# A change to a kernel

A Trainium2 kernel in raw Bass. Each change is traced through the code before it is run; then its result is given, and at the end why.

## The inputs

From the reference program:

~~~python
kernel_name = 'mk_xattn_ffn_d1_seqx_r8_ee8f6a'
~~~

The reference program's inputs, by name, type and shape:

~~~text
x: float32 [4, 256, 128]
ctx_1024: float32 [4, 256, 128]
L0_xattn_Wq: float32 [128, 128]
L0_xattn_bq: float32 [128]
L0_xattn_Wk: float32 [128, 128]
L0_xattn_bk: float32 [128]
L0_xattn_Wv: float32 [128, 128]
L0_xattn_bv: float32 [128]
L0_xattn_Er: float32 [256, 8]
L0_ffn_gate: float32 [128, 8]
L0_ffn_W1: float32 [8, 128, 256]
L0_ffn_b1: float32 [8, 256]
L0_ffn_W2: float32 [8, 256, 128]
L0_ffn_b2: float32 [8, 128]
~~~

## The kernel

This version passes the check below. Parts that the changes do not touch are left out, as marked.

~~~python
from contextlib import ExitStack
import numpy as np
from concourse import mybir
F32 = mybir.dt.float32
BF16 = mybir.dt.bfloat16
ALU = mybir.AluOpType
ACT = mybir.ActivationFunctionType
AX = mybir.AxisListType
B, S, D, H, DH = 4, 256, 128, 16, 8
E, HID = 8, 256
P = 128
TILES = B * S // P
ROWS = 8
GROUPS = 4
BLOCK = ROWS * GROUPS
BLOCKS = B * S // BLOCK
PER_BATCH = S // BLOCK
PER_TILE = P // BLOCK
CHUNKS = 2 * E
HALF = H // 2
HP = HALF * DH
MASK_W = 2 * BLOCK - ROWS
MASKED = -1e30
EPS = 1e-5
SCALE = float(DH) ** -0.5
TIE = 1.2e-38
HT_BUFS = 3
def shape_constants():
    part = np.arange(P)
    row_mask = (part[:, None] % ROWS == np.arange(ROWS)).astype(np.float32)
    head_mask = (part[:, None] // DH == np.arange(H)).astype(np.float32)
    mask_rows = (np.arange(ROWS)[:, None] == np.tile(np.arange(ROWS), H)).astype(np.float32)
    after = np.arange(MASK_W)[None, :] - (BLOCK - ROWS) > np.arange(ROWS)[:, None]
    mask = np.concatenate([mask_rows, np.where(after, MASKED, 0.0).astype(np.float32)], axis=1)
    i, j = np.meshgrid(np.arange(E), np.arange(E), indexing="ij")
    tie = np.broadcast_to(np.where(j < i, TIE, 0.0).astype(np.float32).reshape(1, E * E), (P, E * E))
    wide = np.concatenate([np.eye(P, dtype=np.float32), row_mask, head_mask, tie], axis=1)
    return {"const_wide": np.ascontiguousarray(wide), "const_mask": mask}
def window(k, g):
    return GROUPS * BLOCK * k * (k + 1) // 2 + g * BLOCK * (k + 1)
WINDOWS = window(PER_BATCH, 0)
def er_windows(er):
    padded = [np.pad(er.T, ((0, 0), (r, BLOCK - r))) for r in range(ROWS)]
    shifted = np.concatenate(padded)
    cuts = []
    for k in range(PER_BATCH):
        for g in range(GROUPS):
            row0 = BLOCK * k + ROWS * g
            cuts.append(shifted[:, S - 1 - row0:S - 1 - row0 + BLOCK * (k + 1)])
    return np.ascontiguousarray(np.concatenate(cuts, axis=1))
MIXED = [0, 7, 1, 6, 2, 5, 3, 4]
ORDER = [(b, k) for b in range(B) for k in MIXED]
TILE_OF = [2 * b + k // PER_TILE for b, k in ORDER]
FIRST_BLOCK = [TILE_OF.index(u) for u in range(TILES)]
LAST_BLOCK = [max(n for n in range(BLOCKS) if TILE_OF[n] == u) for u in range(TILES)]
JOBS = [[2 * b, 2 * b + 1] for b in range(B)]
def units_of(n):
    keys = BLOCK * (ORDER[n][1] + 1)
    return [(c, c * P, min(P, keys - c * P)) for c in range((keys + P - 1) // P)]
def together(n):
    return {0: 4, 1: 2}.get(ORDER[n][1], 1)
def pitch(n):
    return BLOCK * (ORDER[n][1] + 1) if together(n) > 1 else S
LAG = 2
FFN_AFTER = [8 * b + 11 + 2 * LAG for b in range(B - 2)]
TURN_AT = {n: [] for n in range(BLOCKS)}
TURN_IN_FFN = {n: [] for n in FFN_AFTER + [BLOCKS - 1]}
for _n in range(BLOCKS):
    _in = [f for f in TURN_IN_FFN if _n <= f < _n + LAG]
    (TURN_IN_FFN[_in[0]] if _in else TURN_AT[_n + LAG]).append(_n)
UNITS_BEFORE = [0]
for _n in range(BLOCKS):
    UNITS_BEFORE.append(UNITS_BEFORE[-1] + len(units_of(_n)))
KV, LN_T, Q, Q_T, ROWS_0, ROWS_1, ROWS_2, ROWS_3 = range(8)
VALUES_T, LN2_T, GATE = range(3)
VW = 32
WARM = (9, 2, 2, 0, 0, 0, 6)
PREP_AT = [[(n // PER_BATCH + 1, n % PER_BATCH)] if n // PER_BATCH + 1 < B else [] for n in range(BLOCKS)]
VALUES_AT = {PER_BATCH * (_u // 2) + PER_BATCH - 1 + _u % 2 + LAG: _u for _u in range(TILES - 2)}
TILE_AT = [[] for n in range(BLOCKS)]
for _j in range(B - 1):
    for _i, _job_step in enumerate([(_j, VALUES_T, 2 * _j), (_j, VALUES_T, 2 * _j + 1), (_j, LN2_T, None),
                                    (_j, GATE, None)]):
        TILE_AT[PER_BATCH * (_j + 1) + LAG + _i].append(_job_step)
def done_count(b, step):
    return 8 * b + 1 + (step if b or step >= ROWS_0 else (LN_T, Q, Q_T, KV).index(step))
def copied_count(b, step):
    return done_count(b, step) - 4 * b
def tile_count(j, step, u=None):
    before = sum(len(tiles) + 2 for tiles in JOBS[:j])
    return before + (JOBS[j].index(u) + 1 if step == VALUES_T else len(JOBS[j]) + step)
def build(nc, t):
    ctx = ExitStack()
    with ctx:
        def sb(name, shape, dt=F32):
            return ctx.enter_context(nc.sbuf_tensor(name, shape, dt))
        def ps(name, shape, dt=F32):
            return ctx.enter_context(nc.psum_tensor(name, shape, dt))
        def sem(name):
            return ctx.enter_context(nc.semaphore(name))
# ... lines 101 to 139 left out
        attn = sb("attn", [P, H, DH])
        x1 = sb("x1", [P, TILES, D])
        stats2 = sb("stats2", [P, 2, 6])
        mean_var2 = sb("mean_var2", [P, 2, 2])
# ... lines 144 to 170 left out
        def prep_bank(b, step):
            if b:
                return prep_ps
            return {KV: tile_ps, LN_T: prep_ps, Q: pt[0], Q_T: pt[1],
                    ROWS_0: sc[1][:, 0:2, :].rearrange("p g n -> p (g n)"),
                    ROWS_1: sc[1][:, 2:4, :].rearrange("p g n -> p (g n)"),
                    ROWS_2: tile_ps, ROWS_3: pt[1]}[step]
        def expand_operands(s, half):
            shape = [P, HALF, ROWS, DH]
            q = q_sb[:, s, half * HP:(half + 1) * HP].rearrange("p (h d) -> p h d", d=DH)
            return (q_expand[:, s, :, 1 - half, :].rearrange("p h (r d) -> p h r d", r=ROWS),
                    q.unsqueeze(2).to_broadcast(shape), row_mask.unsqueeze(1).unsqueeze(3).to_broadcast(shape))
        def heads_operands(b, s, half, g0, g1):
            rows = slice(HP * half, HP * (half + 1))
            shape = [HP, g1 - g0, HALF, ROWS]
            q = qT[rows, s, ROWS * g0:ROWS * g1].rearrange("p (g r) -> p g r", r=ROWS)
            mask = head_mask[rows, HALF * half:HALF * (half + 1)]
            return (q_mix[rows, b % 2, s, half, g0:g1, :, :], q.unsqueeze(2).to_broadcast(shape),
                    mask.unsqueeze(1).unsqueeze(3).to_broadcast(shape))
        def rows_operands(b, i, half):
            rows = slice(HP * (1 - half), HP * (2 - half))
            src = prep_bank(b, ROWS_0 + i)[rows, :].rearrange("p (h g r) -> p g h r", h=4, r=ROWS)
            h0 = 4 * (i % 2)
            return q_mix[rows, b % 2, i // 2, half, :, h0:h0 + 4, :], src
        def spread_operands(b, k, half):
            keys = BLOCK * (k + 1)
            rows = slice(HP * half, HP * (half + 1))
            out = windows[rows, half, window(k, 0):window(k + 1, 0)].rearrange("p (g n) -> p g n", g=GROUPS)
            return out, kT[rows, b, 0:keys].unsqueeze(1).to_broadcast([HP, GROUPS, keys])
        x_loaded = sem("x_loaded")
        rest_loaded = sem("rest_loaded")
        const_loaded = sem("const_loaded")
        er_loaded = sem("er_loaded")
        er7_loaded = sem("er7_loaded")
        er_rest_loaded = sem("er_rest_loaded")
        mask_loaded = sem("mask_loaded")
        wqkv_loaded = sem("wqkv_loaded")
        ctx_loaded = sem("ctx_loaded")
        bias_loaded = sem("bias_loaded")
        ffn_loaded = sem("ffn_loaded")
        stored = sem("stored")
        zeroed = sem("zeroed")
        filled = sem("filled")
        bq_ready = sem("bq_ready")
        var_ready = sem("var_ready")
        rstd_ready = sem("rstd_ready")
        xn_ready = sem("xn_ready")
        prep_done = sem("prep_done")
        prep_copied = sem("prep_copied")
        rows_copied = sem("rows_copied")
        expanded0 = sem("expanded0")
        expanded = sem("expanded")
        mask_ready = sem("mask_ready")
        first_spread = sem("first_spread")
        half_spread = sem("half_spread")
        spread = sem("spread")
        spread0 = sem("spread0")
        k0_copied = sem("k0_copied")
        odd_copied = sem("odd_copied")
        heads0_ready = sem("heads0_ready")
        first_half_ready = sem("first_half_ready")
        heads_ready = sem("heads_ready")
        scores_done = sem("scores_done")
        max_ready = sem("max_ready")
        exp_done = sem("exp_done")
        turned = sem("turned")
        turned_copied = sem("turned_copied")
        pv_done = sem("pv_done")
        pv_copied = sem("pv_copied")
        pv_used = sem("pv_used")
        var2_ready = sem("var2_ready")
        rstd2_ready = sem("rstd2_ready")
        xn2_ready = sem("xn2_ready")
        tile_done = sem("tile_done")
        tile_copied = sem("tile_copied")
        top_ready = sem("top_ready")
        gate_exp_ready = sem("gate_exp_ready")
        gates_ready = sem("gates_ready")
        h_done = sem("h_done")
        relu_done = sem("relu_done")
        expert_done = sem("expert_done")
        added = sem("added")
        dve_chain = sem("dve_chain")
        block = ctx.enter_context(nc.Block())
        @block.sync
        def _(sp):
            x_in = t["x"].rearrange("b (s p) d -> p (b s) d", p=P)
            out = t["out"].rearrange("b (s p) d -> p (b s) d", p=P)
            sp.dma_start(x_sb[:, 0:2, :], x_in[:, 0:2, :]).then_inc(x_loaded, 16)
            sp.dma_start(wqkv[:, :], t["wqkv"]).then_inc(wqkv_loaded, 16)
            for done, k0, k1 in ((er_loaded, 0, 1), (er7_loaded, 7, 8), (er_rest_loaded, 1, 7)):
                c0, c1 = window(k0, 0), window(k1, 0)
                sp.dma_start(windows[HP:P, 0, c0:c1], t["er"][:, c0:c1]).then_inc(done, 16)
                sp.dma_start(windows[0:HP, 1, c0:c1], t["er"][:, c0:c1]).then_inc(done, 16)
            sp.dma_start(x_sb[:, 2:TILES, :], x_in[:, 2:TILES, :]).then_inc(rest_loaded, 16)
            sp.dma_start(ctxT[:, S:B * S], t["ctxT"][:, S:B * S]).then_inc(rest_loaded, 16)
            sp.dma_start(w1[:, :, :], t["w1"].rearrange("e d h -> d e h")).then_inc(ffn_loaded, 16)
            sp.dma_start(w2[:, :, :], t["w2"].rearrange("e (c p) d -> p (e c) d", p=P)).then_inc(ffn_loaded, 16)
            sp.dma_start(b1_col[:, :], t["b1T"]).then_inc(ffn_loaded, 16)
            sp.dma_start(b2_all[:, :, :].rearrange("p e d -> p (e d)"), t["b2"].partition_broadcast(P)
                         ).then_inc(ffn_loaded, 16)
            sp.dma_start(gate_sb[:, :], t["gate"]).then_inc(ffn_loaded, 16)
            for b in range(B):
                sp.wait_ge(added, E * (b + 1))
                sp.dma_start(out[:, 2 * b:2 * b + 2, :], x1[:, 2 * b:2 * b + 2, :]).then_inc(stored, 16)
            sp.wait_ge(stored, 16 * B)
        @block.gpsimd
        def _(pool):
            pool.memset(zeros[:, :], 0.0).then_inc(zeroed, 1)
            pool.memset(minus_half[:, :], -0.5).then_inc(filled, 1)
            pool.memset(v_one[:, :, :, DH:DH + 1], 1.0).then_inc(filled, 1)
            pool.memset(v_one[:, :, :, DH + 1:VW], 0.0).then_inc(filled, 1)
            pool.wait_ge(filled, 3)
            pool.wait_ge(var_ready, 1)
            pool.tensor_tensor(rstd[:, 0:2], var_eps[:, 0:2], minus_half[:, 0:2], ALU.pow).then_inc(rstd_ready, 1)
            pool.memset(probsT[:, 0, :, :], 0.0).then_inc(filled, 1)
            pool.memset(probsT[:, 2, :, :], 0.0).then_inc(filled, 1)
            def expand(u):
                s = u % 2
                if s == 0 or u == 1:
                    pool.wait_ge(prep_copied, copied_count(u // 2, Q))
                if u >= 2:
                    pool.wait_ge(prep_done, 8 * (u // 2 - 1) + (ROWS_1 if s == 0 else ROWS_3) + 1)
                for half in range(2):
                    last = pool.tensor_tensor(*expand_operands(s, half), ALU.mult)
                last.then_inc(expanded, 1)
            def heads(b, s):
                pool.wait_ge(prep_copied, copied_count(b, Q_T))
                tiles = 2 * b + s
                pool.tensor_tensor(*heads_operands(b, s, 0, 0, P // ROWS), ALU.mult).then_inc(first_half_ready, 1)
                pool.wait_ge(first_half_ready, tiles)
                pool.tensor_tensor(*heads_operands(b, s, 1, 0, P // ROWS), ALU.mult).then_inc(heads_ready, 1)
                pool.wait_ge(heads_ready, tiles)
            def spread_keys(b, i):
                k = ORDER[PER_BATCH * b + i][1]
                count = PER_BATCH * (b - 1) + i + 1
                pool.wait_ge(prep_copied, copied_count(b, KV))
                pool.wait_ge(scores_done, count)
                pool.tensor_copy(*spread_operands(b, k, 0)).then_inc(half_spread, 1)
                pool.wait_ge(half_spread, count)
                pool.tensor_copy(*spread_operands(b, k, 1)).then_inc(spread, 1)
                pool.wait_ge(spread, count)
            def power(j):
                pool.wait_ge(var2_ready, j + 1)
                w = len(JOBS[j])
                pool.tensor_tensor(rstd2[:, 0:w], var_eps2[:, 0:w], minus_half[:, 0:w], ALU.pow
                                   ).then_inc(rstd2_ready, 1)
            pool.wait_ge(const_loaded, 16)
            expand(1)
            heads(0, 1)
            pool.wait_ge(var_ready, 2)
            pool.tensor_tensor(rstd[:, 2:TILES], var_eps[:, 2:TILES], minus_half[:, 2:TILES], ALU.pow
                               ).then_inc(rstd_ready, 1)
            for b in range(1, B):
                spread_keys(b, 0)
                if b >= 2:
                    power(b - 2)
                expand(2 * b)
                spread_keys(b, 1)
                heads(b, 0)
                expand(2 * b + 1)
                spread_keys(b, 2)
                heads(b, 1)
                for i in range(3, PER_BATCH):
                    spread_keys(b, i)
            power(B - 2)
            power(B - 1)
        @block.tensor
        def _(pe):
            def prep(b, step):
                out_ps = prep_bank(b, step)
                if step == KV:
                    pe.wait_ge(ctx_loaded, 16)
                    pe.wait_ge(wqkv_loaded, 16)
                    if b > 1:
                        pe.wait_ge(rows_copied, 4 * b)
                    if b > 0:
                        pe.wait_ge(rest_loaded, 32)
                    pe.matmul(out_ps[:, 0:S], wkT[:, :], ctxT[:, b * S:(b + 1) * S], start=True, stop=True)
                    for s in range(2):
                        out = out_ps[:, S + s * P:S + (s + 1) * P]
                        mm = pe.matmul(out, ctxT[:, b * S + s * P:b * S + (s + 1) * P], wvT[:, :],
                                       start=True, stop=True)
                elif step == LN_T:
                    if b > 0:
                        pe.wait_ge(prep_copied, copied_count(b, KV))
                    else:
                        pe.wait_ge(const_loaded, 16)
                    pe.wait_ge(xn_ready, 2 * b + 2)
                    for s in range(2):
                        mm = pe.transpose(out_ps[:, s * P:(s + 1) * P], xn[:, 2 * b + s, :], ident)
                elif step == Q:
                    pe.wait_ge(prep_copied, copied_count(b, LN_T))
                    pe.wait_ge(wqkv_loaded, 16)
                    for s in range(2):
                        out = out_ps[:, s * P:(s + 1) * P]
                        mm = pe.matmul(out, xnT[:, s * P:(s + 1) * P], wqT[:, :], start=True, stop=True)
                elif step == Q_T:
                    pe.wait_ge(prep_copied, copied_count(b, Q))
                    for s in range(2):
                        mm = pe.transpose(out_ps[:, s * P:(s + 1) * P], q_sb[:, s, :], ident)
                else:
                    i = step - ROWS_0
                    s = i // 2
                    if b > 0 and i > 0:
                        pe.wait_ge(rows_copied, 4 * b + i)
                    elif b > 0:
                        pe.wait_ge(prep_copied, copied_count(b, Q_T))
                    elif i > 1:
                        pe.wait_ge(prep_copied, copied_count(0, KV))
                    if b == 0 and s == 0:
                        pe.wait_ge(expanded0, 1)
                    else:
                        pe.wait_ge(expanded, 2 * b + s)
                    for j in range(4):
                        pair = q_expand[:, s, 4 * (i % 2) + j, :, :].rearrange("p a c -> p (a c)")
                        mm = pe.transpose(out_ps[:, j * P:(j + 1) * P], pair, ident)
                mm.then_inc(prep_done, 1)
            def scores(n):
                b, k = ORDER[n]
                s = k // PER_TILE
                if n == FIRST_BLOCK[2 * b + s]:
                    pe.wait_ge(rows_copied, 4 * b + 2 * s + 2)
                    if b:
                        pe.wait_ge(prep_copied, copied_count(b, KV))
                    else:
                        pe.wait_ge(k0_copied, 1)
                    if n == 0:
                        pe.wait_ge(odd_copied, 1)
                        pe.wait_ge(heads0_ready, 1)
                    else:
                        pe.wait_ge(heads_ready, 2 * b + s)
                if n == 0:
                    pe.wait_ge(er_loaded, 32)
                    pe.wait_ge(mask_ready, 1)
                    pe.wait_ge(first_spread, 1)
                elif b == 0:
                    if n == 1:
                        pe.wait_ge(odd_copied, 3)
                        pe.wait_ge(heads0_ready, 2)
                        pe.wait_ge(er7_loaded, 32)
                    elif n == 2:
                        pe.wait_ge(er_rest_loaded, 32)
                    pe.wait_ge(spread0, n)
                else:
                    pe.wait_ge(spread, n - PER_BATCH + 1)
                if n >= 2:
                    pe.wait_ge(exp_done, n - 1)
                if n - 1 in FFN_AFTER:
                    pe.wait_ge(relu_done, E * (FFN_AFTER.index(n - 1) + 1))
                if n - 2 in FFN_AFTER:
                    pe.wait_ge(added, E * (FFN_AFTER.index(n - 2) + 1))
                keys = BLOCK * (k + 1)
                for g in range(GROUPS):
                    row0 = BLOCK * k + ROWS * g
                    group = (row0 - P * s) // ROWS
                    for half in range(2):
                        pe.matmul(sc[n % 2][HP * half:HP * (half + 1), g, 0:keys],
                                  q_mix[:, b % 2, s, half, group, :, :].rearrange("p h r -> p (h r)"),
                                  windows[:, half, window(k, g):window(k, g) + keys],
                                  start=True, stop=False, tile_position=(0, HP * half), skip_group_check=True)
                    shift = P + BLOCK - ROWS - ROWS * g
                    mm = pe.matmul(sc[n % 2][:, g, keys - BLOCK:keys], mask_bf[:, 0:P],
                                   mask_bf[:, shift:shift + BLOCK], start=False, stop=True, skip_group_check=True)
                mm.then_inc(scores_done, 1)
            def turn(n):
                pe.wait_ge(exp_done, n + 1)
                for c, key0, keys in units_of(n):
                    unit = UNITS_BEFORE[n] + c
                    if unit >= 2:
                        pe.wait_ge(turned_copied, unit - 1)
                    elif unit == 1:
                        pe.wait_ge(rows_copied, 4)
                        pe.wait_ge(odd_copied, 3)
                    m = together(n)
                    for i in range(GROUPS // m):
                        mm = pe.transpose(pt[unit % 2][0:m * keys, i * P:(i + 1) * P],
                                          probs[:, n % 3, m * i * pitch(n) + key0:m * i * pitch(n) + key0 + m * keys],
                                          ident)
                    mm.then_inc(turned, 1)
            def values(u):
                b, s = divmod(u, 2)
                pe.wait_ge(turned_copied, UNITS_BEFORE[LAST_BLOCK[u] + 1])
                if u == 0:
                    pe.wait_ge(filled, 5)
                elif s == 0:
                    pe.wait_ge(tile_copied, 2 * b)
                else:
                    pe.wait_ge(pv_copied, u)
                pe.wait_ge(prep_copied, copied_count(b, KV))
                for m in range(H // 4):
                    for c in range(s + 1):
                        for q in range(4):
                            mm = pe.matmul(tile_ps[VW * q:VW * (q + 1), P * m:P * (m + 1)],
                                           v_one[:, 2 * b + c, 4 * m + q, :], probsT[:, s + c, 4 * m + q, :],
                                           start=(c == 0), stop=(c == s), tile_position=(0, VW * q))
                mm.then_inc(pv_done, 1)
            def tile(j, step, u):
                last = JOBS[j][-1]
                if step == VALUES_T:
# ... lines 471 to 473 left out
                    for m in range(H // 4):
                        mm = pe.transpose(tile_ps[:, P * m:P * (m + 1)], pv_sb[:, u % 2, m, :], ident)
                elif step == LN2_T:
                    pe.wait_ge(pv_used, last + 1)
                    pe.wait_ge(xn2_ready, j + 1)
                    for i in range(len(JOBS[j])):
                        mm = pe.transpose(tile_ps[:, P * i:P * (i + 1)], xn2[:, i, :], ident)
                elif step == GATE:
                    pe.wait_ge(tile_copied, 2 * j + 1)
                    pe.wait_ge(ffn_loaded, 80)
# ... lines 484 to 487 left out
            def hidden(b, e):
                i = E * b + e
                if e == 0:
                    pe.wait_ge(tile_copied, 2 * b + 1)
                    pe.wait_ge(exp_done, FFN_AFTER[b] if b < len(FFN_AFTER) else BLOCKS - 1)
                if i >= 2:
                    pe.wait_ge(relu_done, i - 1)
                tok = xn2T[:, 2 * b:2 * b + 2, :].rearrange("p t n -> p (t n)")
                for c in range(2):
                    mm = pe.matmul(h_ps[i % 2][:, c, :], w1[:, e, P * c:P * (c + 1)], tok, start=True, stop=True)
                mm.then_inc(h_done, 1)
            def expert(b, e):
                i = E * b + e
                pe.wait_ge(relu_done, i + 1)
                if e == 0:
                    pe.wait_ge(exp_done, min(FFN_AFTER[b] + 1 if b < len(FFN_AFTER) else BLOCKS, BLOCKS))
                if i >= 2:
                    pe.wait_ge(added, i - 1)
                for s in range(2):
                    for c in range(2):
                        mm = pe.matmul(o_ps[i % 2][:, s, :], hT[:, i % HT_BUFS, c, s * P:(s + 1) * P],
                                       w2[:, 2 * e + c, :], start=(c == 0), stop=(c == 1))
                mm.then_inc(expert_done, 1)
            def ffn(b, n):
                hidden(b, 0)
                hidden(b, 1)
                for m in TURN_IN_FFN[n]:
                    turn(m)
                expert(b, 0)
                for e in range(1, E):
                    if e + 1 < E:
                        hidden(b, e + 1)
                    expert(b, e)
            def keep_clock(count):
                for _ in range(count):
                    pe.matmul(sc[0][:, 0:2, :].rearrange("p g n -> p (g n)"), zeros[:, 0:P], zeros[:, P:],
                              start=True, stop=True)
            pe.wait_ge(zeroed, 1)
            keep_clock(WARM[0])
            for i, step in enumerate((LN_T, Q, Q_T, KV, ROWS_0, ROWS_1)):
                prep(0, step)
                keep_clock(WARM[1 + i])
            for n in range(BLOCKS):
                scores(n)
                if n == 0:
# ... lines 533 to 547 left out
                for j, step, u in TILE_AT[n]:
                    if n in VALUES_AT:
                        tile(j, step, u)
                if n in FFN_AFTER:
                    ffn(FFN_AFTER.index(n), n)
            b, j = B - 2, B - 1
            hidden(b, 0)
            for n in TURN_IN_FFN[BLOCKS - 1][:-1]:
                turn(n)
            values(TILES - 2)
            hidden(b, 1)
            turn(BLOCKS - 1)
            expert(b, 0)
            values(TILES - 1)
# ... lines 562 to 586 left out
        def _(act):
# ... lines 588 to 592 left out
            def rows_out(b, i):
                act.wait_ge(prep_done, done_count(b, ROWS_0 + i))
                out, src = rows_operands(b, i, 0)
                last = act.activation(out, src, ACT.Copy)
                if b or i == 0:
                    out, src = rows_operands(b, i, 1)
                    last = act.activation(out, src, ACT.Copy)
                last.then_inc(rows_copied, 1)
            def exponents(n):
                act.wait_ge(max_ready, n + 1)
                if n >= 3:
                    act.wait_ge(turned, UNITS_BEFORE[n - 2])
                keys = BLOCK * (ORDER[n][1] + 1)
                for g in range(GROUPS):
                    if g == 2 and VALUES_AT.get(n, 0) % 2:
                        values_out(VALUES_AT[n])
                    last = act.activation(probs[:, n % 3, g * pitch(n):g * pitch(n) + keys], sc[n % 2][:, g, 0:keys], ACT.Exp,
                                          bias=neg_max[:, n % 4, g:g + 1])
                last.then_inc(exp_done, 1)
            def values_out(u):
                act.wait_ge(pv_done, u + 1)
                act.activation(pv_sb[:, u % 2, :, :].rearrange("p m n -> p (m n)"), tile_ps[:, :], ACT.Copy
                               ).then_inc(pv_copied, 1)
            def gate_exponents(j):
                act.wait_ge(top_ready, j + 1)
                for i in range(len(JOBS[j])):
                    last = act.activation(gate_exp[:, i, :], logits[:, i, :], ACT.Exp, bias=neg_top[:, i:i + 1],
                                          accum_out=gate_sum[:, i:i + 1])
                last.then_inc(gate_exp_ready, 1)
            def relu(b, e):
                i = E * b + e
                act.wait_ge(h_done, i + 1)
                if i >= HT_BUFS:
                    act.wait_ge(expert_done, i - HT_BUFS + 1)
                if i == 0:
                    act.wait_ge(ffn_loaded, 80)
                for c in range(2):
                    last = act.activation(hT[:, i % HT_BUFS, c, :], h_ps[i % 2][:, c, :], ACT.Relu,
                                          bias=b1_col[:, 2 * e + c:2 * e + c + 1])
                last.then_inc(relu_done, 1)
            act.wait_ge(prep_done, done_count(0, KV))
            act.activation(kT[:, 0, :], prep_bank(0, KV)[:, 0:S], ACT.Identity, bias=bk_col
                           ).then_inc(k0_copied, 1)
            act.wait_ge(k0_copied, 1)
            for half in range(2):
                last = act.activation(*spread_operands(0, ORDER[0][1], half), ACT.Copy)
            last.then_inc(first_spread, 1)
            rows_out(0, 0)
            rows_out(0, 1)
            for n in range(BLOCKS):
                exponents(n)
                if VALUES_AT.get(n, 1) % 2 == 0:
                    values_out(VALUES_AT[n])
                if n == 0:
                    rows_out(0, 2)
                    rows_out(0, 3)
                if n in FFN_AFTER:
                    relu(FFN_AFTER.index(n), 0)
                for b, step in PREP_AT[n]:
                    if step >= ROWS_0:
                        rows_out(b, step - ROWS_0)
                for j, step, u in TILE_AT[n]:
                    if step == GATE:
                        gate_exponents(j)
                if n in FFN_AFTER:
                    for e in range(1, E):
                        relu(FFN_AFTER.index(n), e)
            b = B - 2
            relu(b, 0)
            values_out(TILES - 2)
            relu(b, 1)
            values_out(TILES - 1)
            for e in range(2, 7):
                relu(b, e)
            gate_exponents(B - 1)
            for e in range(7, E):
                relu(b, e)
            for e in range(E):
                relu(b + 1, e)
        @block.vector
        def _(dve):
            chain = [0]
            def link(ins):
                chain[0] += 1
                ins.then_inc(dve_chain, 1)
                dve.wait_ge(dve_chain, chain[0])
            def prep_out(b, step):
                dve.wait_ge(prep_done, done_count(b, step))
                src = prep_bank(b, step)
                if step == LN_T:
                    dve.tensor_copy(xnT[:, :], src[:, 0:S]).then_inc(prep_copied, 1)
                elif step == KV:
                    if b:
                        dve.tensor_scalar(kT[:, b, :], src[:, 0:S], bk_col, None, ALU.add)
                    bv = bv_all.rearrange("p (h d) -> p h d", h=H).unsqueeze(1).to_broadcast([P, 2, H, DH])
                    dve.tensor_tensor(v_one[:, 2 * b:2 * b + 2, :, 0:DH],
                                      src[:, S:2 * S].rearrange("p (s h d) -> p s h d", s=2, h=H),
                                      bv, ALU.add).then_inc(prep_copied, 1)
                elif step == Q:
                    dve.scalar_tensor_tensor(out=q_sb[:, :, :], in0=src[:, 0:S].rearrange("p (s d) -> p s d", s=2),
                                             scalar=SCALE, in1=bq_scaled[:, :].unsqueeze(1).to_broadcast([P, 2, D]),
                                             op0=ALU.mult, op1=ALU.add).then_inc(prep_copied, 1)
                elif step == Q_T:
                    if b:
                        dve.wait_ge(heads_ready, 2 * b - 1)
                    dve.tensor_copy(qT[:, :, :].rearrange("p s n -> p (s n)"), src[:, 0:S]
                                    ).then_inc(prep_copied, 1)
            def expand0():
                dve.wait_ge(prep_copied, copied_count(0, Q))
                for half in range(2):
                    last = dve.tensor_tensor(*expand_operands(0, half), ALU.mult)
                last.then_inc(expanded0, 1)
            def odd_rows(i):
                dve.wait_ge(prep_done, done_count(0, ROWS_0 + i))
                dve.tensor_copy(*rows_operands(0, i, 1)).then_inc(odd_copied, 1)
            def heads0(g0, g1):
                dve.wait_ge(prep_copied, copied_count(0, Q_T))
                for half in range(2):
                    last = dve.tensor_tensor(*heads_operands(0, 0, half, g0, g1), ALU.mult)
                last.then_inc(heads0_ready, 1)
            def spread_keys0(k):
                for half in range(2):
                    last = dve.tensor_copy(*spread_operands(0, k, half))
                last.then_inc(spread0, 1)
            def maxima(n):
                dve.wait_ge(scores_done, n + 1)
                keys = BLOCK * (ORDER[n][1] + 1)
                dve.tensor_reduce(neg_max[:, n % 4, :], sc[n % 2][:, :, 0:keys], AX.X, ALU.max,
                                  negate=True).then_inc(max_ready, 1)
            def turned_out(n):
                k = ORDER[n][1]
                u = TILE_OF[n]
                if u >= 2 and n == FIRST_BLOCK[u]:
                    dve.wait_ge(pv_done, u - 1)
                q0 = BLOCK * (k % PER_TILE)
                for c, key0, keys in units_of(n):
                    unit = UNITS_BEFORE[n] + c
                    dve.wait_ge(turned, unit + 1)
                    if n == 0:
                        dve.wait_ge(filled, 5)
                    m = together(n)
                    dst = probsT[0:keys, k // PER_TILE + c, :, q0:q0 + BLOCK].rearrange("p h (g r) -> p g h r", r=ROWS)
                    for j in range(m):
                        src = pt[unit % 2][j * keys:(j + 1) * keys, 0:GROUPS // m * P]
                        last = dve.tensor_copy(dst[:, j::m, :, :], src.rearrange("p (g h r) -> p g h r", h=H, r=ROWS))
                    last.then_inc(turned_copied, 1)
            def residual(j, u):
                i = JOBS[j].index(u)
                pv = tile_ps[:, :].rearrange("p (h c) -> p h c", h=H)
                link(dve.reciprocal(inv_sum[:, :], pv[:, :, DH]))
                dve.tensor_tensor(attn[:, :, :], pv[:, :, 0:DH],
                                  inv_sum[:, :].unsqueeze(2).to_broadcast([P, H, DH]), ALU.mult).then_inc(pv_used, 1)
                dve.wait_ge(pv_used, u + 1)
                link(dve.tensor_tensor(x1[:, u, :], attn[:, :, :].rearrange("p h d -> p (h d)"), x_sb[:, u, :],
                                       ALU.add))
                link(dve.bn_stats(stats2[:, i, :], x1[:, u, :]))
                link(dve.bn_aggr(mean_var2[:, i, :], stats2[:, i, :]))
                if u == JOBS[j][-1]:
                    dve.tensor_scalar(var_eps2[:, 0:i + 1], mean_var2[:, 0:i + 1, 1], EPS, None, ALU.add
                                      ).then_inc(var2_ready, 1)
            def norm2(j):
                dve.wait_ge(rstd2_ready, j + 1)
                if j:
                    dve.wait_ge(tile_done, tile_count(j - 1, LN2_T))
                for i, u in enumerate(JOBS[j]):
                    last = dve.tensor_scalar(xn2[:, i, :], x1[:, u, :], mean_var2[:, i, 0:1], rstd2[:, i:i + 1],
                                             ALU.subtract, ALU.mult)
                last.then_inc(xn2_ready, 1)
            def tile_out(j, step, u):
                dve.wait_ge(tile_done, tile_count(j, step, u))
                u0, w = JOBS[j][0], len(JOBS[j])
                if step == VALUES_T:
                    residual(j, u)
                elif step == LN2_T:
                    dve.tensor_copy(xn2T[:, u0:u0 + w, :].rearrange("p t n -> p (t n)"), tile_ps[:, 0:w * P]
                                    ).then_inc(tile_copied, 1)
                elif step == GATE:
                    dve.tensor_copy(logits[:, 0:w, :].rearrange("p t e -> p (t e)"), tile_ps[:, 0:w * E]
                                    ).then_inc(tile_copied, 1)
# ... lines 772 to 799 left out
            def add_expert(b, e):
                i = E * b + e
                if e == 0:
                    dve.wait_ge(gates_ready, b + 1)
                else:
                    dve.wait_ge(added, i)
                tiles = (2 * b, 2 * b + 1)
                for u in tiles:
                    last = dve.scalar_tensor_tensor(out=x1[:, u, :], in0=b2_all[:, e, :],
                                                    scalar=gates[:, u, e:e + 1], in1=x1[:, u, :],
                                                    op0=ALU.mult, op1=ALU.add)
                link(last)
                dve.wait_ge(expert_done, i + 1)
                for s, u in enumerate(tiles):
                    last = dve.scalar_tensor_tensor(out=x1[:, u, :], in0=o_ps[i % 2][:, s, :],
                                                    scalar=gates[:, u, e:e + 1], in1=x1[:, u, :],
                                                    op0=ALU.mult, op1=ALU.add)
                last.then_inc(added, 1)
            def variances(u0, u1):
                for u in range(u0, u1):
                    ins = dve.bn_stats(stats[:, u, :], x_sb[:, u, :])
                link(ins)
                for u in range(u0, u1):
                    ins = dve.bn_aggr(mean_var[:, u, :], stats[:, u, :])
                link(ins)
                dve.tensor_scalar(var_eps[:, u0:u1], mean_var[:, u0:u1, 1], EPS, None, ALU.add
                                  ).then_inc(var_ready, 1)
            def norm1(u0, u1):
                for u in range(u0, u1):
                    dve.tensor_scalar(xn[:, u, :], x_sb[:, u, :], mean_var[:, u, 0:1], rstd[:, u:u + 1],
                                      ALU.subtract, ALU.mult).then_inc(xn_ready, 1)
            dve.wait_ge(x_loaded, 16)
            variances(0, 2)
            dve.wait_ge(rstd_ready, 1)
            norm1(0, 2)
            dve.wait_ge(bias_loaded, 16)
            dve.tensor_scalar(bq_scaled[:, :], bq_all, SCALE, None, ALU.mult).then_inc(bq_ready, 1)
            prep_out(0, LN_T)
            dve.wait_ge(bq_ready, 1)
            prep_out(0, Q)
            dve.wait_ge(const_loaded, 16)
            expand0()
            dve.wait_ge(mask_loaded, 16)
            dve.tensor_copy(mask_bf[:, :], mask_sb[:, :]).then_inc(mask_ready, 1)
            prep_out(0, Q_T)
            heads0(0, GROUPS)
            odd_rows(1)
            dve.wait_ge(k0_copied, 1)
            prep_out(0, KV)
            spread_keys0(ORDER[1][1])
            heads0(GROUPS, P // ROWS)
            for n in range(BLOCKS):
                maxima(n)
                if 1 <= n < PER_BATCH - 1:
                    spread_keys0(ORDER[n + 1][1])
                if n == 0:
                    odd_rows(2)
                    odd_rows(3)
                    dve.wait_ge(rest_loaded, 32)
                    variances(2, TILES)
                if n % PER_BATCH == PER_BATCH - 2 and n // PER_BATCH + 2 < B:
                    norm1(2 * (n // PER_BATCH + 2), 2 * (n // PER_BATCH + 3))
                for b, step in PREP_AT[n]:
                    if step < ROWS_0:
                        prep_out(b, step)
                if n == 0:
                    dve.wait_ge(rstd_ready, 2)
                    norm1(2, 4)
                for j, step, u in TILE_AT[n]:
                    if n not in VALUES_AT:
                        tile_out(j, step, u)
                for m in TURN_AT[n]:
                    turned_out(m)
                for j, step, u in TILE_AT[n]:
                    if n in VALUES_AT:
                        tile_out(j, step, u)
                    elif step == VALUES_T:
                        norm2(j)
                    elif step == GATE:
                        pick(j)
                if n in FFN_AFTER:
                    b = FFN_AFTER.index(n)
                    for m in TURN_IN_FFN[n]:
                        turned_out(m)
                    add_expert(b, 0)
                    for e in range(1, E):
                        add_expert(b, e)
            b, j = B - 2, B - 1
            for n in TURN_IN_FFN[BLOCKS - 1]:
                turned_out(n)
            add_expert(b, 0)
            add_expert(b, 1)
            tile_out(j, VALUES_T, TILES - 2)
            add_expert(b, 2)
            tile_out(j, VALUES_T, TILES - 1)
            add_expert(b, 3)
            norm2(j)
            add_expert(b, 4)
            tile_out(j, LN2_T, None)
            add_expert(b, 5)
            tile_out(j, GATE, None)
            add_expert(b, 6)
            pick(j)
            add_expert(b, 7)
# ... lines 904 to 906 left out
def kernel(x, ctx_1024, L0_xattn_Wq, L0_xattn_bq, L0_xattn_Wk, L0_xattn_bk, L0_xattn_Wv, L0_xattn_bv,
# ... lines 908 to 926 left out
    t = {k: nc.dram_tensor("in_" + k, v.shape, mybir.dt.from_np(v.dtype), kind="ExternalInput").ap()
         for k, v in arrays.items()}
    t["out"] = nc.dram_tensor("out", (B, S, D), F32, kind="ExternalOutput").ap()
# ... lines 930 to 933 left out
~~~

## The check

Each version is built for the chip and then run in the instruction-level simulator with its race detector on. The run must end, and the outputs must be finite and agree with the reference within bounds. A version can fail by a data race, a semaphore race, a deadlock, NaN or inf, wrong values, a read of memory that it has not written, or a refusal by the build. The simulator fills memory that was never written with NaN and refuses most reads of bytes that still belong to an earlier tile. The race detector takes semaphore waits and drains, with what follows from them, as order. Queue order serves between TensorE's matmuls and transposes, except in the row-tile case below; on another engine it does not order a compute instruction's write after an earlier compute instruction's read, whatever the distance. It also counts as data races, when nothing orders them, two engines on one PSUM bank and 32-partition quadrant, reads included; two matmuls from different row tiles of one tiling mode into one bank and quadrant; and two Pool instructions in which different Q7 cores both read or both write the same 16 partitions, the cores being counted from each operand's start partition. A wait on an engine's compute instruction covers its earlier compute instructions. Most reads of SBUF or PSUM bytes last written under another tensor's name are refused, padding included.

## Change 1, to the kernel above

~~~diff
--- before.py
+++ after.py
@@ -222,9 +222,7 @@
         expanded = sem("expanded")
         mask_ready = sem("mask_ready")
         first_spread = sem("first_spread")
-        half_spread = sem("half_spread")
-        spread = sem("spread")
-        spread0 = sem("spread0")
+        spread = [sem(f"spread_{k}") for k in range(PER_BATCH)]
         k0_copied = sem("k0_copied")
         odd_copied = sem("odd_copied")
         heads0_ready = sem("heads0_ready")
@@ -264,15 +262,31 @@
                 sp.dma_start(windows[0:HP, 1, c0:c1], t["er"][:, c0:c1]).then_inc(done, 16)
             sp.dma_start(x_sb[:, 2:TILES, :], x_in[:, 2:TILES, :]).then_inc(rest_loaded, 16)
             sp.dma_start(ctxT[:, S:B * S], t["ctxT"][:, S:B * S]).then_inc(rest_loaded, 16)
+            def spread_keys(b, k):
+                for half in range(2):
+                    sp.dma_start(*spread_operands(b, k, half)).then_inc(spread[k], 16)
+            def store(b):
+                sp.wait_ge(added, E * (b + 1))
+                sp.dma_start(out[:, 2 * b:2 * b + 2, :], x1[:, 2 * b:2 * b + 2, :]).then_inc(stored, 16)
+            sp.wait_ge(k0_copied, 1)
+            for _, k in ORDER[1:PER_BATCH]:
+                spread_keys(0, k)
             sp.dma_start(w1[:, :, :], t["w1"].rearrange("e d h -> d e h")).then_inc(ffn_loaded, 16)
             sp.dma_start(w2[:, :, :], t["w2"].rearrange("e (c p) d -> p (e c) d", p=P)).then_inc(ffn_loaded, 16)
             sp.dma_start(b1_col[:, :], t["b1T"]).then_inc(ffn_loaded, 16)
             sp.dma_start(b2_all[:, :, :].rearrange("p e d -> p (e d)"), t["b2"].partition_broadcast(P)
                          ).then_inc(ffn_loaded, 16)
             sp.dma_start(gate_sb[:, :], t["gate"]).then_inc(ffn_loaded, 16)
-            for b in range(B):
-                sp.wait_ge(added, E * (b + 1))
-                sp.dma_start(out[:, 2 * b:2 * b + 2, :], x1[:, 2 * b:2 * b + 2, :]).then_inc(stored, 16)
+            for n in range(BLOCKS - PER_BATCH):
+                b, k = ORDER[n + PER_BATCH]
+                sp.wait_ge(scores_done, n + 1)
+                if n % PER_BATCH == 0:
+                    sp.wait_ge(prep_copied, copied_count(b, KV))
+                spread_keys(b, k)
+                if n - 1 in FFN_AFTER:
+                    store(FFN_AFTER.index(n - 1))
+            for b in range(sum(at + 1 < BLOCKS - PER_BATCH for at in FFN_AFTER), B):
+                store(b)
             sp.wait_ge(stored, 16 * B)
         @block.gpsimd
         def _(pool):
@@ -301,15 +315,6 @@
                 pool.wait_ge(first_half_ready, tiles)
                 pool.tensor_tensor(*heads_operands(b, s, 1, 0, P // ROWS), ALU.mult).then_inc(heads_ready, 1)
                 pool.wait_ge(heads_ready, tiles)
-            def spread_keys(b, i):
-                k = ORDER[PER_BATCH * b + i][1]
-                count = PER_BATCH * (b - 1) + i + 1
-                pool.wait_ge(prep_copied, copied_count(b, KV))
-                pool.wait_ge(scores_done, count)
-                pool.tensor_copy(*spread_operands(b, k, 0)).then_inc(half_spread, 1)
-                pool.wait_ge(half_spread, count)
-                pool.tensor_copy(*spread_operands(b, k, 1)).then_inc(spread, 1)
-                pool.wait_ge(spread, count)
             def power(j):
                 pool.wait_ge(var2_ready, j + 1)
                 w = len(JOBS[j])
@@ -322,17 +327,12 @@
             pool.tensor_tensor(rstd[:, 2:TILES], var_eps[:, 2:TILES], minus_half[:, 2:TILES], ALU.pow
                                ).then_inc(rstd_ready, 1)
             for b in range(1, B):
-                spread_keys(b, 0)
                 if b >= 2:
                     power(b - 2)
                 expand(2 * b)
-                spread_keys(b, 1)
                 heads(b, 0)
                 expand(2 * b + 1)
-                spread_keys(b, 2)
                 heads(b, 1)
-                for i in range(3, PER_BATCH):
-                    spread_keys(b, i)
             power(B - 2)
             power(B - 1)
         @block.tensor
@@ -404,16 +404,14 @@
                     pe.wait_ge(er_loaded, 32)
                     pe.wait_ge(mask_ready, 1)
                     pe.wait_ge(first_spread, 1)
-                elif b == 0:
-                    if n == 1:
-                        pe.wait_ge(odd_copied, 3)
-                        pe.wait_ge(heads0_ready, 2)
-                        pe.wait_ge(er7_loaded, 32)
-                    elif n == 2:
-                        pe.wait_ge(er_rest_loaded, 32)
-                    pe.wait_ge(spread0, n)
-                else:
-                    pe.wait_ge(spread, n - PER_BATCH + 1)
+                elif n == 1:
+                    pe.wait_ge(odd_copied, 3)
+                    pe.wait_ge(heads0_ready, 2)
+                    pe.wait_ge(er7_loaded, 32)
+                elif n == 2:
+                    pe.wait_ge(er_rest_loaded, 32)
+                if n:
+                    pe.wait_ge(spread[k], 32 * (b if k == ORDER[0][1] else b + 1))
                 if n >= 2:
                     pe.wait_ge(exp_done, n - 1)
                 if n - 1 in FFN_AFTER:
@@ -710,10 +708,6 @@
                 for half in range(2):
                     last = dve.tensor_tensor(*heads_operands(0, 0, half, g0, g1), ALU.mult)
                 last.then_inc(heads0_ready, 1)
-            def spread_keys0(k):
-                for half in range(2):
-                    last = dve.tensor_copy(*spread_operands(0, k, half))
-                last.then_inc(spread0, 1)
             def maxima(n):
                 dve.wait_ge(scores_done, n + 1)
                 keys = BLOCK * (ORDER[n][1] + 1)
@@ -846,12 +840,9 @@
             odd_rows(1)
             dve.wait_ge(k0_copied, 1)
             prep_out(0, KV)
-            spread_keys0(ORDER[1][1])
             heads0(GROUPS, P // ROWS)
             for n in range(BLOCKS):
                 maxima(n)
-                if 1 <= n < PER_BATCH - 1:
-                    spread_keys0(ORDER[n + 1][1])
                 if n == 0:
                     odd_rows(2)
                     odd_rows(3)
~~~

### Trace

1. Hunks in order.
 - Semaphores: `half_spread`, `spread` and `spread0` go; a list `spread[0..7]` comes.
 - SP: `spread_keys(b, k)` issues two DMAs kT -> windows, 16 each on `spread[k]`. Batch 0 goes out after `k0_copied`, before the FFN loads. A loop over n = 0..23 issues batches 1 to 3 and holds one store. The remaining stores follow.
 - Pool: `spread_keys` goes, with its waits on `prep_copied`, `scores_done`, `half_spread` and `spread`.
 - PE `scores`: the wait becomes `spread[k] >= 32*b` for k = 0 and `32*(b+1)` otherwise.
 - DVE: `spread_keys0` and its calls go.

2. Constants: BLOCKS = 32, PER_BATCH = 8, MIXED = 0,7,1,6,2,5,3,4, FFN_AFTER = [15, 23]. ORDER[n+8] has the same k as ORDER[n], one batch later.

3. Who fills each window before its read? n = 0 (k = 0, b = 0) still comes from ACT with `first_spread`. SP's `ORDER[1:PER_BATCH]` gives k = 7,1,6,2,5,3,4 for batch 0. Trip n = 0 writes (1,0), trip 8 writes (2,0), trip 23 writes (3,4). Every (b,k) is therefore written once.

4. Counts. For k = 7, n = 1 waits 32, n = 9 waits 64 and n = 25 waits 128; the increments reach 32, 64 and 128. For k = 0, n = 8 waits 32*1, n = 16 waits 64 and n = 24 waits 96; ACT's batch-0 fill adds nothing, so the totals match.

5. Can two in-flight DMAs satisfy one wait early? The pair on `spread[k]` totals exactly 32, and PE waits for the full total. The next pair is issued only after `sp.wait_ge(scores_done, n + 1)` for the same k, which follows PE's wait on the previous pair. No later increment can fill an earlier wait, as the Trainium skill's DMA page warns for shared semaphores. No semaphore race here.

6. Overwriting windows: trip n writes the region scores(n) read. `scores_done` is incremented by the last matmul of scores(n), which covers its earlier ones. The er loads fill `[HP:P, 0]` and `[0:HP, 1]`, while the spreads fill `[0:HP, 0]` and `[HP:P, 1]`, which are disjoint. For (1,0), the earlier ACT write is ordered by `first_spread` -> PE -> `scores_done`.

7. Source kT: batch 0 is ordered by `k0_copied`. For b >= 1, DVE writes kT, then the `tensor_tensor` increments `prep_copied` to 4b+1 = `copied_count(b, KV)`. SP waits for that at n = 0, 8 and 16, and the DVE increment covers the earlier `tensor_scalar`. Each batch has its own kT slot, so no later write hits it.

8. Is the DMA legal? Both sides have 64 partitions in dim 0, 4 groups next, and contiguous keys last. The source's zero step is a broadcast, which the Trainium skill's DMA page allows for a source; the destination names each element once. At 64 x 4 rows per DMA, the descriptor count is far below the limit. SP cannot cast, so kT and windows need one dtype. The declarations are in lines left out; `windows` takes `t["er"]` by SP DMA too, so it has er's dtype, but kT's is not shown. This remains the open risk, with no printed line showing a mismatch.

9. SP blocking: `sp.wait_ge(k0_copied, 1)` now precedes the FFN loads. `k0_copied` needs PE's KV step, hence wqkv and the other startup loads; those on SP precede the wait. The er, rest and ctxT DMAs also precede it. `ffn_loaded` is first needed much later. No cycle.

10. Stores: trip 16 issues (3,0), then `store(0)` waits `added >= 8`. The FFN after n = 15 needs spreads only up to scores(15) or (16), issued by trips 7 and 8. scores(17) needs `added` 8 itself and its spread from trip 9. The sum counts 16 < 24 but not 24 < 24, giving 1, so the tail does stores 1, 2 and 3. All four reach `stored` = 64.

11. Pool lost its `scores_done` waits. Does heads(2,0) overwrite q_mix slot 0 while batch 0's scores read it? heads waits `prep_copied >= 12`. DVE's Q_T step for b = 2 runs at n = 11, after `maxima(11)` waited `scores_done >= 12`. Batch 0 ends at 8, so it is closed transitively. For b = 3, Q_T sits at n = 19, after `scores_done` 20, against batch 1's 16.

12. expand(2b) over q_expand slot 0: it keeps `prep_done >= 8(b-1)+6`, the ROWS_1 count; slot 1 keeps 8(b-1)+8. q_sb arrives by `prep_copied` Q. The old spread waits are not needed.

13. Pool core overlap: heads half 1 starts at partition 64, so its core 0 touches partitions an expand served with core 4. The `first_half_ready` wait covers the half-0 heads and the expand before it; the `heads_ready` wait closes the other side before the next expand or power. Removing the copies leaves no unguarded neighbour pair.

14. power(0) waits `var2_ready` 1 from DVE at n = 11. Before that, DVE needs `heads_ready >= 3`, from heads(1,1), which Pool issues before power(0). For b = 3, the same step at n = 19 needs 5 from heads(2,1), again before power(1). Pool only waits less than before.

15. DVE/PE side effects: PE's `spread0` wait also covered earlier DVE work. sc reuse is held by `exp_done >= n-1`, which follows `max_ready`; at n = 1, `odd_copied` 3 and `rows_copied` 2 cover sc[1]. DVE's qT rewrite for b = 1 follows `heads0_ready` 2 -> scores(1) -> `maxima(1)`. pt[1] keeps `rows_copied` 4 and `odd_copied` 3.

16. Forecast weighing: the riskiest new access is SP's DMA over windows after earlier scores, closed by `sp.wait_ge(scores_done, n + 1)`. Counts, deadlock paths and the removed Pool waits all close. The residual doubt is kT's hidden dtype, which would show as a build refusal. A pass is expected.

Verdict before the run: it passes the check (chance of passing: 84 in 100).

### Result

The version passed the check.

## Why change 1 passed

A near version deadlocked:

~~~text
DeadlockException: Deadlock detected!
simulate(): machine quiescent with 5 timeline(s) still parked — deadlock:
  Core 0: SP is stuck at I-2872 (UnconditionalBranch, just after kernel.py:270): stored (Sem111) is 48 and must be >= 64. Everything found on this core that adds to it has run; SP I-162 (DMACopy, kernel.py:270) is the last in program order.
  Core 0: PL is stuck at I-2886 (EventSemaphore, just after kernel.py:321): barrier_Pool_Activation_PE_DVE_SP_gather (Sem96) is 3 and must be >= 4. SP I-2883 (Drain, just after kernel.py:270) would add 1, but comes 1 instruction after I-2872, where SP is stuck.
[cut]
~~~

From that version to this one:

~~~diff
--- before.py
+++ after.py
@@ -286,6 +286,6 @@
                 if n - 1 in FFN_AFTER:
                     store(FFN_AFTER.index(n - 1))
-            store(B - 2)
-            store(B - 1)
+            for b in range(sum(at + 1 < BLOCKS - PER_BATCH for at in FFN_AFTER), B):
+                store(b)
             sp.wait_ge(stored, 16 * B)
         @block.gpsimd
~~~

The easiest place to break was the store bookkeeping. `FFN_AFTER` is [15, 23], and the new SP loop runs `for n in range(BLOCKS - PER_BATCH)`, so n is 0 to 23. The guard `if n - 1 in FFN_AFTER` fires at n = 16 and issues `store(0)`. It would fire again at n = 24, which the loop never reaches.

The near version followed the loop with only `store(B - 2)` and `store(B - 1)`, which are stores 2 and 3. With store 0 that makes three increments of 16. Its message says so: `stored` "is 48 and must be >= 64", and everything that adds to it has run. SP therefore parks at `sp.wait_ge(stored, 16 * B)`. The Pool line is a consequence: the barrier stays at 3 because SP's drain comes after the stuck instruction.

This version computes the start of the tail: `sum(at + 1 < BLOCKS - PER_BATCH for at in FFN_AFTER)` counts 16 < 24 and rejects 24 < 24. The tail starts at 1 and issues stores 1, 2 and 3, so `stored` reaches 64.

The rule comes from the code: a wait target must not exceed the increments that will be issued, and the final wait on `stored` must equal their total so that it covers every store. The moved copies hold too: `spread[k]` rises 32 per fill by SP, and `scores_done` gates each refill.

On a chip. No chip run of this version is shown, and a pass in the simulator leaves that open.

The trace in hindsight. The forecast was right. Step 10 decided it: it ran the sum, got 1, and counted stores 0 to 3 to `stored` = 64, exactly what the near version missed. Steps 4 to 6 close the new semaphores and the window overwrite; steps 11, 13 and 14 close the removed Pool waits.

Step 15 has one wrong value: "at n = 1, `odd_copied` 3 and `rows_copied` 2". Block 1 is `FIRST_BLOCK[1]`, so the wait there is 4*0 + 2*1 + 2 = 4; the value 2 belongs to n = 0. The cover of sc[1] holds either way.

Step 8 rested on left-out declarations for the dtype of kT. The pass settles that doubt: build and simulator accepted the SP copies.

To carry over. When per-batch stores are split between a bounded loop with a shifted guard and a tail, list which batch each part issues for the real constants, and check that the increments add up to the final wait.
